# A change to a kernel

A Trainium2 kernel in Tile. Each change is traced through the code before it is run; then its result is given, and at the end why.

## The inputs

From the reference program:

~~~python
kernel_name = 'mk_conv_seq_d4_conv_nchw512_3b5af4'
~~~

The reference program's inputs, by name, type and shape:

~~~text
x: float32 [8, 512, 32, 32]
L0_conv_Wf: float32 [64, 512]
L0_conv_bf: float32 [64]
L0_conv_gamma_f: float32 [64]
L0_conv_beta_f: float32 [64]
L0_conv_Wg: float32 [64, 512]
L0_conv_bg: float32 [64]
L0_conv_gamma_g: float32 [64]
L0_conv_beta_g: float32 [64]
L0_conv_Wh: float32 [64, 512]
L0_conv_bh: float32 [64]
L0_conv_Wv: float32 [512, 64]
L0_conv_bv: float32 [512]
L1_conv_gamma: float32 [512]
L1_conv_beta: float32 [512]
L1_conv_wq: float32 [512, 512]
L1_conv_bq: float32 [512]
L1_conv_wk: float32 [512, 512]
L1_conv_bk: float32 [512]
L1_conv_wv: float32 [512, 512]
L1_conv_bv: float32 [512]
L1_conv_wp: float32 [512, 512]
L1_conv_bp: float32 [512]
L2_conv_W_w: float32 [384, 512]
L2_conv_W_b: float32 [384]
L2_conv_Z_w: float32 [512, 128]
L2_conv_bn_gamma: float32 [512]
L2_conv_bn_beta: float32 [512]
L2_conv_bn_mean: float32 [512]
L2_conv_bn_var: float32 [512]
L3_conv_rsign_bias: float32 [512]
L3_conv_W: float32 [512, 512]
L3_conv_bn_gamma: float32 [512]
L3_conv_bn_beta: float32 [512]
L3_conv_bn_mean: float32 [512]
L3_conv_bn_var: float32 [512]
L3_conv_pr_slope: float32 [512]
L3_conv_pr_shift: float32 [512]
L3_conv_pr_bias: float32 [512]
~~~

## The kernel

This version passes the check below. Parts that the changes do not touch are left out, as marked.

~~~python
from contextlib import ExitStack
import concourse.bass as bass
import concourse.tile as tile
from concourse import mybir
from concourse._compat import with_exitstack
from concourse.masks import make_identity
F32 = mybir.dt.float32
F16 = mybir.dt.float16
I32 = mybir.dt.int32
AF = mybir.ActivationFunctionType
ALU = mybir.AluOpType
AX = mybir.AxisListType
PSUM = bass.MemoryType.PSUM
P = 128
B = 8
C = 512
N = 1024
CC = C // P
NT = N // P
HF = 512
NH = N // HF
NTH = HF // P
MID = 64
NPAIR = B // 2
EPS = 1e-5
GROUP = 16
# ... lines 27 to 54 left out
COL = {n: 4 * i for i, n in enumerate(VEC512)}
COL.update({n: 4 * len(VEC512) + i for i, n in enumerate(VEC64)})
COL["L2_conv_W_b"] = 4 * len(VEC512) + len(VEC64)
NCOL = COL["L2_conv_W_b"] + 2
NSTEP = 11
GUARD = 1e20
RATIO = 8.0
PACK = 1026.0
ROUND = 1.5 * 2.0**23
EBUFS = 8
# ... lines 65 to 82 left out
):
    nc = tc.nc
    mm = nc.tensor.matmul
    const = ctx.enter_context(tc.tile_pool(name="const", bufs=1))
    wpool = ctx.enter_context(tc.tile_pool(name="weights", bufs=1))
    keep = ctx.enter_context(tc.tile_pool(name="keep", bufs=1))
    xpool = ctx.enter_context(tc.tile_pool(name="x", bufs=2))
    stat = ctx.enter_context(tc.tile_pool(name="stat", bufs=2))
    spin = ctx.enter_context(tc.tile_pool(name="spin", bufs=2))
    fpool = ctx.enter_context(tc.tile_pool(name="f", bufs=2))
    dram = ctx.enter_context(tc.tile_pool(name="dram", bufs=1, space=bass.MemoryType.DRAM))
    psum = {}
    def wide():
        return psum["wide"].tile([P, N], F32, tag="wide", name="wide")
    def quad():
        return psum["bank"].tile([P, 4, P], F32, tag="bank", name="quad")
    def bank():
        return psum["bank"].tile([P, HF], F32, tag="bank", name="bank")
    def psum_pools(stack, wides, banks):
        psum.clear()
        for name, n in (("wide", wides), ("bank", banks)):
            if n:
                psum[name] = stack.enter_context(
                    tc.tile_pool(name=f"{name}{n}", bufs=n, space=PSUM, reuse_waits="tile")
                )
    def load_x(b, split=False):
        t = xpool.tile([P, CC, N], F32, tag="x", name="xt")
        src = x[b].rearrange("(cc p) n -> p cc n", p=P)
        for cc in range(CC):
            for ns in [half(h) for h in range(NH)] if split and not cc else [slice(0, N)]:
                nc.sync.dma_start(out=t[:, cc, ns], in_=src[:, cc, ns])
        return t
    def half(i):
        return bass.ts(i, HF)
    def side(i):
        return slice(i * MID, (i + 1) * MID)
    sbw = {}
    def load_w(name, src, shape, pool=wpool, eng=nc.sync, tag=None):
        t = pool.tile(shape, F32, tag=tag or name, name=name)
        eng.dma_start(out=t, in_=src)
        sbw[name] = t
        return t
    early = ctx.enter_context(ExitStack())
    psum_pools(early, 2, 4)
    a1 = early.enter_context(tc.tile_pool(name="a1", bufs=1))
    fg = sbw["fg"] = a1.tile([P, CC, P], F32, tag="fg", name="fg")
    for cc in range(CC):
        nc.scalar.dma_start(out=fg[:, cc, :], in_=w_fg[:, cc, :])
    first = load_x(0, True)
    load_w("h", w_h, [P, CC, MID], a1, nc.scalar)
    ident = const.tile([P, P], F32, tag="ident", name="ident")
    make_identity(nc, ident)
    def block_ones(size, value, name):
        n = P // size
        member = const.tile([P, n], F32, tag=name + "_m", name=name + "_m")
        nc.vector.tensor_reduce(
            member, ident.rearrange("p (g j) -> p g j", j=size), AX.X, ALU.add
        )
        t = const.tile([P, n, size], F32, tag=name, name=name)
        nc.vector.tensor_scalar(
            t, member.unsqueeze(2).to_broadcast([P, n, size]), value, None, ALU.mult
        )
        return t.rearrange("p g j -> p (g j)")
    mask2 = block_ones(MID, 1.0, "mask2")
    gmat = block_ones(GROUP, 1.0 / GROUP, "gmat")
    fold = a1.tile([P, 2, MID], F32, tag="fold", name="fold")
# ... lines 149 to 152 left out
    ct = const.tile([P, NCOL], F32, tag="ct", name="ct")
    nc.scalar.dma_start(out=ct, in_=cols)
    bg_row = const.tile([P, P], F32, tag="bg_row", name="bg_row")
    bvc = const.tile([P, CC], F32, tag="bvc", name="bvc")
    bhc = const.tile([P, 1], F32, tag="bhc", name="bhc")
    wv2 = const.tile([P, C], F32, tag="wv2", name="wv2")
    for i in range(2):
        nc.gpsimd.dma_start(out=bhc[side(i), :], in_=rows[0:MID].rearrange("(p o) -> p o", o=1))
    def load_rows():
        nc.sync.dma_start(out=bg_row, in_=rows[MID + C :].partition_broadcast(P))
        nc.sync.dma_start(out=bvc, in_=rows[MID : MID + C].rearrange("(cc p) -> p cc", p=P))
        for i in range(2):
            nc.sync.dma_start(out=wv2[side(i), :], in_=w_v0)
    minus_half = const.tile([P, CC], F32, tag="minus_half", name="minus_half")
    nc.gpsimd.memset(minus_half, -0.5)
    quarters = const.tile([P, NSTEP], F32, tag="quarters", name="quarters")
    for s in range(NSTEP):
        nc.gpsimd.memset(quarters[:, s : s + 1], 0.25**s)
    def vec(name):
        return ct[:, COL[name] : COL[name] + CC]
    def col(name, i):
        return ct[:, COL[name] + i : COL[name] + i + 1]
    def rsqrt_eps(pool, var, n, name):
        v = pool.tile([P, n], F32, tag=name + "_v", name=name + "_v")
        r = pool.tile([P, n], F32, tag=name + "_r", name=name + "_r")
        e = pool.tile([P, n], F32, tag=name + "_e", name=name + "_e")
        nc.vector.tensor_scalar(v, var, EPS, None, ALU.add)
        nc.gpsimd.tensor_tensor(r, v, minus_half[:, 0:n], ALU.pow)
        nc.vector.tensor_tensor(e, r, r, ALU.mult)
        nc.vector.tensor_tensor(e, e, v, ALU.mult)
        nc.vector.tensor_scalar(e, e, -0.5, 1.5, ALU.mult, ALU.add)
        nc.vector.tensor_tensor(r, r, e, ALU.mult)
        return r
    f_dram = [dram.tile([P, HF], F32, name=f"f_dram{b}") for b in range(B)]
    gm = [keep.tile([P, 3, P], F32, tag=f"gm{j}", name=f"gm{j}") for j in range(NPAIR)]
    sw3 = wpool.tile([P, CC, C // 2], F16, tag="sw3", name="sw3")
    round3 = const.tile([P, 1], F32, tag="round3", name="round3")
    nc.gpsimd.memset(round3, ROUND)
    ps3 = const.tile([P, CC], F32, tag="ps3", name="ps3")
    pb3 = const.tile([P, CC], F32, tag="pb3", name="pb3")
    rb3 = const.tile([P, CC], F32, tag="rb3", name="rb3")
    sa3 = const.tile([P, CC], F32, tag="sa3", name="sa3")
    cb3 = const.tile([P, CC], F32, tag="cb3", name="cb3")
    nc3 = const.tile([P, CC], F32, tag="nc3", name="nc3")
    qb3 = const.tile([P, CC], F32, tag="qb3", name="qb3")
    inv2 = const.tile([P, CC], F32, tag="inv2", name="inv2")
    bb2 = const.tile([P, CC], F32, tag="bb2", name="bb2")
    wu = wpool.tile([P, CC, C], F32, tag="wu", name="wu")
    wo = wpool.tile([P, CC, C], F32, tag="wo", name="wo")
    bu = const.tile([P, CC], F32, tag="bu", name="bu")
    bo = const.tile([P, CC], F32, tag="bo", name="bo")
    bvo = const.tile([P, CC], F32, tag="bvo", name="bvo")
    su = wpool.tile([P, 3, 2, C // 2], F32, tag="su", name="su")
    so = wpool.tile([P, 3, 2, C // 2], F32, tag="so", name="so")
    order = [B - 2, B - 1] + list(range(B - 2))
    resident, pvs = {}, {}
    def evacuate(k, dst, ps, bias):
        if k % 2:
            nc.scalar.activation(dst, ps, AF.Identity, bias=bias)
        else:
            nc.vector.tensor_scalar(dst, ps, bias, None, ALU.add)
    def load_f(b):
        t = fpool.tile([P, HF], F32, tag="f", name="fb")
        nc.sync.dma_start(out=t, in_=f_dram[b])
        return t
    def weights0(b):
        rr = side(b % 2)
        ps = bank()
        mm(out=ps, lhsT=gm[b // 2][rr, 0, :], rhs=wv2[rr, :], start=True, stop=True)
        t = fpool.tile([P, C], F32, tag="pv", name="pv", bufs=2)
        if b % 2:
            nc.vector.tensor_copy(t, ps)
        else:
            nc.scalar.copy(t, ps)
        return t
    def quarters_of(t, rows, cols):
        return [t[:, rows[k], cols[m]] for m in range(2) for k in range(2)]
    def sums_of(a, more, queued=False):
        a11, a12, a21, a22 = a
        s1, s2, s4 = more
        tt = nc.vector.tensor_tensor
        first = tt(s1, a21, a22, ALU.add)
        if queued:
            tc.keep_in_program_order(first)
        tt(s2, s1, a11, ALU.subtract)
        tt(a21, a11, a21, ALU.subtract)
        tt(s4, a12, s2, ALU.subtract)
        return {"A11": a11, "A12": a12, "A22": a22, "S1": s1, "S2": s2, "S3": a21, "S4": s4}
    def differences_of(b, more):
        b11, b12, b21, b22 = b
        t1, t2, t4, t3 = (list(more) + [b12])[:4]
        tt = nc.vector.tensor_tensor
        tt(t1, b12, b11, ALU.subtract)
        tt(t2, b22, t1, ALU.subtract)
        tt(t3, b22, b12, ALU.subtract)
        tt(t4, b21, t2, ALU.subtract)
        return {"B11": b11, "B21": b21, "B22": b22, "T1": t1, "T2": t2, "T3": t3, "T4": t4}
    def seven(term, c11, c12, c21, c22, b1=None, b2=None, exp=None, then=None):
        def move(dst, ps, bias):
            if bias is None:
                nc.scalar.copy(dst, ps)
            else:
                nc.scalar.activation(dst, ps, AF.Identity, bias=bias)
        def plus(ps, bias, u, dst):
            if bias is None:
                nc.vector.tensor_tensor(dst, ps, u, ALU.add)
            else:
                nc.vector.scalar_tensor_tensor(dst, ps, bias, u, ALU.add, ALU.add)
        pa, va = term(None, "A11", "B11", True, False)
        nc.scalar.copy(c21, va)
        yield
        _, vb = term(None, "S2", "T2", True, True)
        plus(vb, None, c21, c21)
        yield
        pd, vd = term(None, "S3", "T3", True, False)
        plus(vd, None, c21, c22)
        yield
        pc, vc = term(None, "S1", "T1", True, False)
        move(c12, vc, b2)
        nc.gpsimd.tensor_tensor(c22, c22, c12, ALU.add)
        yield
        term(pa, "A12", "B21", False, True)
        if exp is None:
            move(c11, va, b1)
        else:
            nc.scalar.activation(c11, va, AF.Exp, scale=exp)
        yield
        term(pc, "S4", "B22", False, True)
        plus(vc, b1, c21, c12)
        yield
        term(pd, "A22", "T4", False, True)
        plus(vd, b2, c21, c21)
        if then is not None:
            then()
        yield
    def product_of(lt, rhs, view=None, parts=1):
        def term(ps, ka, kb, first, last):
            fresh = ps is None
            if fresh:
                ps = bank()
            w = HF // parts
            for q in range(parts):
                for k in range(2):
                    mm(
                        out=ps[:, q * w : (q + 1) * w],
                        lhsT=lt(ka, kb, q, k),
                        rhs=rhs(ka, kb, q, k),
                        start=first and q == 0 and k == 0,
                        stop=last and k == 1,
                        skip_group_check=True,
                    )
            return ps, ps if view is None else view(ps)
        return term
    weights = {}
    def enter(xt, f, pv):
        st = stat.tile([P, CC, NH, 6], F32, tag="st1", name="st1")
        mv = stat.tile([P, CC, 2], F32, tag="mv1", name="mv1")
        for oc in range(CC):
            banks = [bank() for h in range(NH)]
            for h, ps in enumerate(banks):
                mm(
                    out=ps,
                    lhsT=pv[side(h), bass.ts(oc, P)],
                    rhs=f[side(h), :],
                    start=True,
# ... lines 318 to 327 left out
        ps = bank()
        mean = stat.tile([P, CC], F32, tag="mean1", name="mean1")
        dev = stat.tile([P, CC], F32, tag="dev1", name="dev1")
        nc.vector.tensor_tensor(mv[:, :, 0], mv[:, :, 0], bo, ALU.subtract)
        mm(out=ps[:, 0:CC], lhsT=gmat, rhs=mv[:, :, 0], start=True, stop=True)
# ... lines 333 to 337 left out
        ps = bank()
        mm(out=ps[:, 0:CC], lhsT=gmat, rhs=dev, start=True, stop=True)
        sc = rsqrt_eps(stat, ps[:, 0:CC], CC, "r1")
        bi = stat.tile([P, CC], F32, tag="bi1", name="bi1")
# ... lines 342 to 348 left out
    def normal(env, xt, alone=False):
        sc, bi = norm
        ht = env["big"].tile([P, CC, N], F32, tag="h", name="h")
        for ns in [half(h) for h in range(NH)] if alone else [slice(0, N)]:
            for cc in range(CC):
                s1, b1 = sc[:, cc : cc + 1], bi[:, cc : cc + 1]
                hs, xs = ht[:, cc, ns], xt[:, cc, ns]
                if cc % 2 and not alone:
                    nc.scalar.activation(hs, xs, AF.Identity, bias=b1, scale=s1)
                else:
                    nc.vector.tensor_scalar(hs, xs, s1, b1, ALU.mult, ALU.add)
        return ht
    chunks = [slice(0, 2), slice(2, 4)]
    def split_h(env, ht):
        hs = env["big"].tile([P, 3, 2, HF], F32, tag="hs", name="hs")
        b = [ht[:, chunks[k], half(n)] for k in range(2) for n in range(2)]
        return differences_of(b, [hs[:, i] for i in range(3)])
    def make_u(env, hb, got):
        ut = env["big"].tile([P, CC, N], F32, tag="uv", name="ut")
        wa = weights["u"]
        def done():
            us = env["big"].tile([P, 3, 2, HF], F32, tag="us", name="us")
            got.append(
                sums_of(quarters_of(ut, chunks, [half(0), half(1)]), [us[:, i] for i in range(3)])
            )
        for i in range(2):
            term = product_of(
                lambda a, b, q, k: wa[a][:, k, bass.ts(i, P)],
                lambda a, b, q, k: hb[b][:, k, :],
            )
            yield from seven(
                term,
                ut[:, i, half(0)],
                ut[:, i, half(1)],
# ... lines 383 to 385 left out
                bu[:, 2 + i : 3 + i],
                then=done if i else None,
            )
    def make_v(hb, vt):
        wa = weights["o"]
        w = C // 2
        for i in range(0, NTH, 2):
            term = product_of(
                lambda a, b, q, k: hb[b][:, k, bass.ts(i + q, P)],
                lambda a, b, q, k: wa[a][:, k, :],
                lambda ps: ps.rearrange("p (q c) -> p q c", q=2),
                2,
            )
            lo, hi = slice(i, i + 2), slice(NTH + i, NTH + i + 2)
            yield from seven(
                term, vt[:, lo, 0:w], vt[:, hi, 0:w], vt[:, lo, w:], vt[:, hi, w:]
            )
    def scores1(env, hb, ua, es):
        scale = float(C) ** -0.5
        esum = env["small"].tile([P, N], F32, tag="esum", name="esum", bufs=1)
        for i in range(NTH):
            lo, hi = (env["e"].tile([P, N], F32, tag="e", name="e") for _ in range(2))
            es[i], es[NTH + i] = lo, hi
            term = product_of(
                lambda a, b, q, k: hb[b][:, k, bass.ts(i, P)],
                lambda a, b, q, k: ua[a][:, k, :],
            )
            yield from seven(
                term, lo[:, half(0)], hi[:, half(0)], lo[:, half(1)], hi[:, half(1)], exp=scale
            )
            nc.scalar.activation(lo[:, half(1)], lo[:, half(1)], AF.Exp, scale=scale)
            nc.scalar.activation(hi, hi, AF.Exp, scale=scale)
            if i == 0:
                nc.vector.tensor_tensor(esum, lo, hi, ALU.add)
            else:
                nc.vector.tensor_tensor(esum, esum, lo, ALU.add)
                nc.vector.tensor_tensor(esum, esum, hi, ALU.add)
        es.append(esum)
    def values1(env, xt, vt, es, r, more):
        tt = nc.vector.tensor_tensor
        small = env["small"]
        w = C // 2
        a11, a12, a21, a22 = quarters_of(
            vt, [slice(0, NTH), slice(NTH, NT)], [slice(0, w), slice(w, C)]
        )
        s2 = more[:, 0, :].rearrange("p (t c) -> p t c", c=w)
        t2 = more[:, 1:3, :].rearrange("p i (t n) -> p (i t) n", n=HF)
        e11, e12, e21, e22 = (
            [es[k * NTH + t][:, half(n)] for t in range(NTH)] for k in range(2) for n in range(2)
        )
        def group(ps, a, e, r_, first, last):
            for t in range(NTH):
                mm(
                    out=ps,
                    lhsT=a[:, t, bass.ts(r_, P)],
                    rhs=e[t],
                    start=first and t == 0,
                    stop=last and t == NTH - 1,
                    skip_group_check=True,
                )
        def scaled(dst, oc, h):
            nc.vector.tensor_tensor(dst, dst, r[:, h, :], ALU.mult)
            xs = xt[:, oc, half(h)]
            nc.gpsimd.tensor_tensor(xs, xs, dst, ALU.add)
        def temp(k):
            return small.tile([P, HF], F32, tag=("half_a", "half_b")[k], name="o_" + "ab"[k])
# ... lines 452 to 458 left out
        for i in range(2):
            group(pa[i], a11, e11, i, True, False)
            nc.scalar.copy(u[i], pa[i])
            yield
        tt(a11, s2, a11, ALU.add)
        for t in range(NTH):
            tt(e11[t], e22[t], t2[:, t, :], ALU.subtract)
        for i in range(2):
            group(pa[i], a12, e21, i, False, True)
            d = temp(1)
            tt(d, pa[i], r[:, 0, :], ALU.mult)
            xs = xt[:, i, half(0)]
            nc.gpsimd.tensor_tensor(xs, xs, d, ALU.add)
            yield
        tt(a12, a12, s2, ALU.subtract)
# ... lines 474 to 482 left out
        for i in range(2):
            group(pc[i], a11, e11, i, True, False)
            nc.scalar.copy(p5[i], pc[i])
            yield
        for i in range(2):
            group(pc[i], a12, e22, i, False, True)
            d = temp(i)
            tt(d, pc[i], u[i], ALU.add)
# ... lines 491 to 493 left out
        for i in range(2):
            group(pd[i], a21, e12, i, True, False)
            tt(p5[i], p5[i], u[i], ALU.add)
            tt(p5[i], pd[i], p5[i], ALU.add)
            scaled(p5[i], 2 + i, 1)
            yield
        for i in range(2):
            group(pd[i], a22, e21, i, False, True)
            tt(u[i], pd[i], u[i], ALU.add)
            scaled(u[i], 2 + i, 0)
            yield
    def project2(env, xt, made):
        big = env["big"]
        tpg = big.tile([P, 3, N], F32, tag="us", name="tpg")
        tt, pt = tpg[:, 0:1, :], tpg[:, 1:2, :]
        gt = tpg[:, 2, :].rearrange("p (t c) -> p t c", c=P)
        wa = weights["tp"]
        xb = differences_of(
            [xt[:, chunks[k], half(n)] for k in range(2) for n in range(2)],
            [env["e"].tile([P, 2, HF], F32, tag="e", name="xd") for i in range(4)],
        )
        term = product_of(lambda a, b, q, k: wa[a][:, k, :], lambda a, b, q, k: xb[b][:, k, :])
        yield from seven(
            term,
            tt[:, 0, half(0)],
            tt[:, 0, half(1)],
# ... lines 520 to 540 left out
    def close2(xt, att, h):
        for oc in range(CC):
            ps = bank()
            mm(out=ps, lhsT=sbw["z"][:, bass.ts(oc, P)], rhs=att, start=True, stop=True)
            xs = xt[:, oc, half(h)]
            nc.vector.tensor_tensor(xs, ps, xs, ALU.add)
    def leave(env, xt, dst, halves=range(NH), signs=None, stop=False):
        small = env["small"]
        for h in halves:
            sg = env["e"].tile([P, CC, HF], F16, tag="e", name="sg")
# ... lines 551 to 556 left out
            for j in range(CC // 2):
                both = env["e"].tile([P, 2, HF], F32, tag="e", name="both")
                y1, y2 = both[:, 0, :], both[:, 1, :]
                def product(lt):
                    ps = bank()
                    for cc in range(CC):
                        mm(
                            out=ps,
                            lhsT=lt[:, cc, bass.ts(j, P)],
                            rhs=sg[:, cc, :],
                            start=cc == 0,
                            stop=cc == CC - 1,
                        )
                    return ps
# ... lines 571 to 580 left out
                for y, ps, oc in ((y1, sums[0], j), (y2, sums[1], j + 2)):
# ... lines 582 to 584 left out
                    up = small.tile([P, HF], F32, tag="half_a", name="up3")
# ... lines 586 to 616 left out
    def unpacked(env):
        t = env["big"].tile([P, 2 * CC, N], F16, tag="h", name="signs")
        lo, hi = (t[:, i].rearrange("p (cc c) -> p cc c", c=C // 2) for i in range(2))
        near = env["big"].tile([P, 6, HF], F32, tag="hs", name="near")
        near = near[:, 0:2, :].rearrange("p i (cc c) -> p (i cc) c", c=C // 2)
        nc.vector.tensor_scalar(near, sw3, 1.0 / PACK, ROUND, ALU.mult, ALU.add)
        nc.vector.tensor_scalar(hi, near, ROUND, None, ALU.subtract)
        nc.vector.scalar_tensor_tensor(lo, hi, -PACK, sw3, ALU.mult, ALU.add)
        return lo, hi
    def count_bad(env):
        g = 2 * B * 4
        fine = env["small"].tile([g, NH, P], F32, tag="half_a", name="fine")
        other = env["small"].tile([g, NH, P], F32, tag="half_b", name="other")
        nbad = late.tile([g, 1], F32, tag="nbad", name="nbad")
# ... lines 631 to 643 left out
        ps = bank()
        mm(out=ps[0:1, 0:1], lhsT=nbad, rhs=ones2[0:g, 0:1], start=True, stop=True)
# ... lines 646 to 648 left out
    def channels(ap):
        return ap.rearrange("(cc p) n -> p cc n", p=P)
    def scores2(env, pt, tt, fill):
        es, esum = [], None
        for t in range(NT):
            e = env["e"].tile([P, N], F32, tag="e", name="e")
# ... lines 655 to 664 left out
            if t == 1:
                esum = env["small"].tile([P, N], F32, tag="esum", name="esum", bufs=1)
# ... lines 667 to 672 left out
    def inverse_sums(env, esum, row):
        ps = bank()
# ... lines 675 to 682 left out
        r = env["small"].tile([P, HF], F32, tag="rsum", name="rsum", bufs=1)
        nc.vector.reciprocal(r, ps)
        full = env["small"].tile([P, NH, HF], F32, tag="rfull", name="rfull", bufs=1)
# ... lines 686 to 694 left out
    def inverse_rows(env, esum, row):
        full = env["small"].tile([P, NH, HF], F32, tag="rfull", name="rfull", bufs=1)
        for h in range(NH):
            ps = bank()
            mm(out=ps, lhsT=ones2, rhs=esum[:, half(h)], start=True, stop=True)
            nc.vector.reciprocal(full[:, h, :], ps)
            nc.sync.dma_start(
                out=guard[4 * row : 4 * row + 4, h, :],
                in_=full[0:1, h, :].rearrange("o (a b) -> o a b", b=P),
            )
        return full
    def entering(n):
        b = order[n]
        f = load_f(b)
        def steps():
            while b // 2 not in ready:
                next(behind)
            if b % 2 == 0:
                for i in (b, b + 1):
                    pvs[i] = weights0(i)
            yield from enter(resident[b], f, pvs.pop(b))
        return steps()
    rest3 = []
    verdict = []
    def fast(env, n, hb, ua):
        b = order[n]
        xt = resident.pop(b)
        more = n + 1 < B
        ahead = iter(())
        count = [0]
        def chore(every):
            count[0] += 1
            if count[0] % every == 0:
                next(behind, None)
        es = [None] * NT
        for k, _ in enumerate(scores1(env, hb, ua, es)):
# ... lines 731 to 746 left out
        for _ in ahead:
            pass
        esum = es.pop()
        vt = env["big"].tile([P, NT, C], F32, tag="uv", name="vt")
        for k, _ in enumerate(make_v(hb, vt)):
# ... lines 752 to 754 left out
        scratch = env["big"].tile([P, 3, N], F32, tag="us", name="scratch")
        got = []
        steps = iter(())
        for k, _ in enumerate(values1(env, xt, vt, es, r, scratch)):
# ... lines 759 to 767 left out
        def fill(k=1):
            for _ in range(k):
                next(steps, None)
        made = []
        for k, _ in enumerate(project2(env, xt, made)):
            fill(k > 5)
        tt, pt, gt = made
        es, esum = scores2(env, pt, tt, lambda t: fill(t % 2))
        banks, r = [None, None], None
        def values2(h, ts):
# ... lines 778 to 787 left out
            if t == NT - 1:
                att = env["small"].tile([P, HF], F32, tag="half_b", name="att")
                nc.vector.tensor_tensor(att, banks[h], r[:, h, :], ALU.mult)
                return att
        dst = channels(out[b])
# ... lines 793 to 810 left out
        else:
# ... lines 812 to 826 left out
            next(after)
            next(count)
            for _ in after:
                pass
        return hb, got[0] if more else None
    def chain(j, split):
        ff, gg, gh = (gm[j][:, i, :] for i in range(3))
        tr = spin.tile([P, NSTEP + 1], F32, tag="tr", name="tr")
        def column(name):
            return spin.tile([P, 1], F32, tag=name, name=name)
        def products(a, at):
            ps = [bank()] if not split else [bank(), bank()]
            pa, pb = ps[0][:, 0:P], ps[-1][:, 0:P] if split else ps[0][:, P : 2 * P]
            mm(out=pa, lhsT=at, rhs=a, start=True, stop=True)
            mm(out=pb, lhsT=a, rhs=at, start=True, stop=True)
            return ps[0], pa, pb
        def evict(got, r=None, again=None, full=None):
            both, pa, pb = got
            cur = spin.tile([P, 2, P], F32, tag="cur", name="cur")
            parts = [(cur[:, 0], pa), (cur[:, 1], pb)]
            if not split:
                parts = [(cur.rearrange("p i c -> p (i c)"), both[:, 0 : 2 * P])]
            for i, (dst, ps) in enumerate(parts):
                if r is None:
                    if i or not split:
                        nc.scalar.copy(dst, ps)
                    else:
                        nc.vector.tensor_copy(dst, ps)
                elif i:
                    nc.scalar.activation(dst, ps, AF.Copy, scale=full)
                elif again is None:
                    nc.vector.tensor_scalar(dst, ps, r, None, ALU.mult)
                else:
                    nc.vector.tensor_scalar(dst, ps, r, again, ALU.mult, ALU.mult)
            return cur
        def diagonal(u, v):
            d = spin.tile([P, P], F32, tag="diag", name="diag", bufs=1)
            t = column("tj")
            nc.vector.tensor_tensor(d, u, v, ALU.mult)
            nc.vector.tensor_reduce(t, d, AX.X, ALU.add)
            return t
        def total(t, s):
            ps = bank()
            mm(out=ps[:, 0:1], lhsT=mask2, rhs=t, start=True, stop=True)
            nc.vector.tensor_copy(tr[:, s : s + 1], ps[:, 0:1])
# ... lines 872 to 878 left out
        root, half_ = column("root"), column("half_")
        nc.gpsimd.tensor_tensor(root, tr[:, 0:1], minus_half[:, 0:1], ALU.pow)
        nc.vector.tensor_tensor(half_, root, root, ALU.mult)
        nc.vector.tensor_tensor(half_, half_, tr[:, 0:1], ALU.mult)
# ... lines 883 to 885 left out
        for s in range(1, NSTEP + 1):
            cur = evict(products(cur[:, 0], cur[:, 1]))
            yield
            got = products(cur[:, 0], cur[:, 1])
            if t is None:
                cur = evict(got)
            else:
                total(t, s - 1)
                r, r2, r4 = column("r"), column("r2"), column("r4")
# ... lines 895 to 902 left out
        ln = spin.tile([P, NSTEP], F32, tag="ln", name="ln")
# ... lines 904 to 922 left out
    def chains():
        for j in rest:
            yield from chain(j, False)
    behind = chains()
    env = {}
    a2 = early.enter_context(tc.tile_pool(name="a2", bufs=2))
    fs, gs = ([a1.tile([P, HF], F32, tag=f"{n}{b}", name=f"{n}{b}") for b in range(B)] for n in "fg")
    ht_pair = [a1.tile([P, NT, P], F32, tag=f"ht{j}", name=f"ht{j}") for j in range(NPAIR)]
    st = a1.tile([P, 2, B, 6], F32, tag="st", name="st")
    def turn(b, src, dst, k):
        tp = quad()
        for i in range(4):
            nc.tensor.transpose(tp[:, i, :], src[:, bass.ts(i, P)], ident)
        to = dst.rearrange("p (h t) c -> p h t c", t=4)[:, :, :, side(b % 2)]
        tp = tp.rearrange("p t (h c) -> p h t c", c=MID)
        if k:
            nc.scalar.copy(to, tp)
        else:
            nc.vector.tensor_copy(to, tp)
    def sign_weights():
        w3 = sbw["w3"]
        sign = a1.tile([P, CC, C], F16, tag="sign", name="sign")
        absw = a1.tile([P, 2, C], F32, tag="absw", name="absw")
        for cc in range(CC):
            nc.scalar.activation(sign[:, cc, :], w3[:, cc, :], AF.Sign)
            nc.scalar.activation(absw[:, min(cc, 1), :], w3[:, cc, :], AF.Abs)
            if cc:
                nc.vector.tensor_tensor(absw[:, 0, :], absw[:, 0, :], absw[:, 1, :], ALU.add)
        lo, hi = sign[:, :, 0 : C // 2], sign[:, :, C // 2 :]
        nc.vector.scalar_tensor_tensor(sw3, hi, PACK, lo, ALU.mult, ALU.add)
        return absw[:, 0, :]
    def scale_signs(total):
        ones = a1.tile([P, 1], F32, tag="ones", name="ones")
        nc.vector.memset(ones, 1.0)
        ps = bank()
        for oc in range(CC):
            mm(
                out=ps[:, oc : oc + 1],
                lhsT=total[:, bass.ts(oc, P)],
                rhs=ones,
                start=True,
                stop=True,
            )
        a = rsqrt_eps(a1, vec("L3_conv_bn_var"), CC, "r3")
        nc.vector.tensor_tensor(a, a, vec("L3_conv_bn_gamma"), ALU.mult)
        nc.vector.tensor_tensor(cb3, a, vec("L3_conv_bn_mean"), ALU.mult)
        nc.vector.tensor_tensor(cb3, vec("L3_conv_bn_beta"), cb3, ALU.subtract)
        nc.vector.tensor_tensor(cb3, cb3, vec("L3_conv_pr_shift"), ALU.subtract)
        nc.vector.scalar_tensor_tensor(sa3, ps[:, 0:CC], 1.0 / C, a, ALU.mult, ALU.mult)
        a = rsqrt_eps(a1, vec("L2_conv_bn_var"), CC, "r2")
        nc.vector.tensor_tensor(inv2, a, vec("L2_conv_bn_gamma"), ALU.mult)
        nc.vector.tensor_tensor(bb2, inv2, vec("L2_conv_bn_mean"), ALU.mult)
        nc.vector.tensor_tensor(bb2, vec("L2_conv_bn_beta"), bb2, ALU.subtract)
        nc.vector.tensor_tensor(rb3, vec("L3_conv_rsign_bias"), bb2, ALU.add)
        nc.vector.tensor_tensor(cb3, cb3, bb2, ALU.add)
        slope = vec("L3_conv_pr_slope")
        nc.vector.tensor_scalar(ps3, slope, -1.0, 1.0, ALU.mult, ALU.add)
        nc.vector.tensor_tensor(pb3, slope, cb3, ALU.mult)
        nc.vector.tensor_tensor(pb3, pb3, vec("L3_conv_pr_bias"), ALU.add)
        nc.vector.tensor_scalar(nc3, cb3, -1.0, None, ALU.mult)
        nc.vector.tensor_tensor(qb3, cb3, vec("L3_conv_pr_bias"), ALU.add)
    def scale_z():
        rep = a1.tile([P, CC, P], F32, tag="absw", name="rep")
        nc.vector.tensor_copy(rep, inv2.unsqueeze(2).to_broadcast([P, CC, P]))
        ps = bank()
        for oc in range(CC):
            mm(out=ps[:, bass.ts(oc, P)], lhsT=rep[:, oc, :], rhs=ident, start=True, stop=True)
        nc.vector.tensor_tensor(sbw["z"], sbw["z"], ps, ALU.mult)
    nat = {}
    def natural(name, tag):
        t = nat[name] = a1.tile([P, CC, C], F32, tag=tag, name="nat_" + name)
        for i in range(CC // 2):
            tp = wide().rearrange("p (o c j) -> p o c j", o=2, j=P)
            for k in range(2):
                for cc in range(CC):
                    nc.tensor.transpose(
                        tp[:, k, cc, :], sbw[name][:, cc, bass.ts(2 * i + k, P)], ident
                    )
            dst = t[:, 2 * i : 2 * i + 2, :].rearrange("p o (c j) -> p o c j", j=P)
            nc.scalar.copy(dst[:, 0], tp[:, 0])
            nc.vector.tensor_copy(dst[:, 1], tp[:, 1])
            yield
    later = {
        1: [("w3", w_3, a1)],
        2: [("q", w_q, a1)],
        3: [("k", w_k, a1)],
        4: [("v", w_v, a1)],
        6: [("z", w_z, wpool), ("tpg", w_tpg, wpool)],
    }
    shapes = {"z": [P, C], "tpg": [P, CC, 3 * P]}
    w0 = [sbw["fg"][:, :, 0:MID], sbw["fg"][:, :, MID:], sbw["h"]]
    last = None
    for b in range(B):
        xt = load_x(b) if b else first
        for name, src, pool in later.get(b, ()):
            load_w(name, src, shapes.get(name, [P, CC, C]), pool)
# ... lines 1019 to 1023 left out
        def products(i, cc):
            for h in range(NH):
                mm(
                    out=banks[i][side(h), :],
                    lhsT=w0[i][:, cc, :],
                    rhs=xt[:, cc, half(h)],
                    start=cc == 0,
                    stop=cc == CC - 1,
                )
# ... lines 1033 to 1036 left out
        for i in range(3):
            if b == B - 1 and i == 2:
                for _ in natural("q", "w3"):
                    pass
            if b or i == 2:
                for cc in range(CC):
                    products(i, cc)
            if i == 0:
                nc.scalar.copy(fs[b], banks[i])
                nc.vector.bn_stats(st[:, 0, b, :], fs[b])
            elif i == 1:
                nc.vector.tensor_copy(gs[b], banks[i])
                nc.vector.bn_stats(st[:, 1, b, :], gs[b])
                if last is not None:
                    turn(last[0], last[1], ht_pair[last[0] // 2], 0)
        hraw = a2.tile([P, HF], F32, tag="hraw", name="hraw")
        nc.scalar.activation(hraw, banks[2], AF.Identity, bias=bhc)
        last = b, hraw
        if b == 3:
            total3 = sign_weights()
        if b == 5:
            scale_signs(total3)
    def product(lt, rhs, dst, vector):
        for i in range(CC // 2):
            ps = wide()
            for k in range(2):
                for oc in range(CC):
                    mm(
                        out=ps[:, half(k)],
                        lhsT=lt[:, oc, bass.ts(2 * i + k, P)],
                        rhs=rhs[:, oc, :],
                        start=oc == 0,
                        stop=oc == CC - 1,
                    )
                    if k == 0 or oc < CC - 1:
                        yield
            to = dst[:, 2 * i : 2 * i + 2, :].rearrange("p o c -> p (o c)")
            if i % 2 and vector:
                nc.vector.tensor_copy(to, ps)
            else:
                nc.scalar.copy(to, ps)
            yield
    def biases():
        for w, rhs, dst in (
            (nat["k"], [col("L1_conv_bq", k) for k in range(CC)], bu),
            (sbw["p"], [bvc[:, k : k + 1] for k in range(CC)], bo),
        ):
            for i in range(CC):
                ps = bank()
                for k in range(CC):
                    mm(
                        out=ps[:, 0:1],
                        lhsT=w[:, k, bass.ts(i, P)],
                        rhs=rhs[k],
                        start=k == 0,
                        stop=k == CC - 1,
                    )
                if dst is bu:
                    nc.vector.tensor_copy(bu[:, i : i + 1], ps[:, 0:1])
                else:
                    nc.vector.tensor_tensor(
                        bo[:, i : i + 1], ps[:, 0:1], col("L1_conv_bp", i), ALU.add
                    )
                yield
        nc.vector.tensor_tensor(bvo, bo, vec("L0_conv_bv"), ALU.add)
    def gram(j, i, lt, rhs):
        ps = wide()
        for t in range(NT):
            mm(
                out=ps[:, 0:P],
                lhsT=lt[:, t, :],
                rhs=rhs[:, t, :],
                start=t == 0,
                stop=t == NT - 1,
            )
            if t == NT // 2 - 1:
                yield
        nc.vector.tensor_tensor(gm[j][:, i, :], ps[:, 0:P], mask2, ALU.mult)
        yield
    def turned_pair(j):
        ft = a2.tile([P, NT, P], F32, tag="ft", name="ft")
        gt = a2.tile([P, NT, P], F32, tag="gt", name="gt")
        for src, dst in ((fs, ft), (gs, gt)):
            for i in range(2):
                turn(2 * j + i, src[2 * j + i], dst, i)
            yield ft, gt
    def grams(j):
        for ft, gt in turned_pair(j):
            yield
        for i, lt, rhs in ((0, ft, ft), (1, gt, gt), (2, ht_pair[j], gt)):
            yield from gram(j, i, lt, rhs)
    def relu(b, i):
        t = (fs, gs)[i][b]
        nc.scalar.activation(t, t, AF.Relu, bias=bi0[:, i : i + 1], scale=sc0[:, i : i + 1])
        if i == 0:
            nc.sync.dma_start(out=f_dram[b], in_=t)
    mv = a1.tile([P, 2, 2], F32, tag="mv", name="mv")
    mean = a1.tile([P, 2], F32, tag="mean", name="mean")
    dev = a1.tile([P, 2], F32, tag="dev", name="dev")
    for i in range(2):
        nc.vector.bn_aggr(mv[:, i, :], st[:, i, :, :])
    nat_k = natural("k", "q")
    next(nat_k)
    turn(last[0], last[1], ht_pair[last[0] // 2], 0)
    ps = bank()
    mm(out=ps[:, 0:2], lhsT=fold, rhs=mv[:, :, 0], start=True, stop=True)
# ... lines 1143 to 1146 left out
    ps = bank()
    mm(out=ps[:, 0:2], lhsT=fold, rhs=dev, start=True, stop=True)
    sc0 = rsqrt_eps(a1, ps[:, 0:2], 2, "r0")
    bi0 = a1.tile([P, 2], F32, tag="bi0", name="bi0")
    m0 = a1.tile([P, 2], F32, tag="m0", name="m0")
# ... lines 1152 to 1157 left out
    nc.vector.tensor_tensor(bi0, bi0, beta, ALU.add)
    jl = order[0] // 2
    for i in range(2):
        for k in range(2):
            relu(2 * jl + k, i)
    next(nat_k)
    def sums_u():
        a11, a12, a21, a22 = quarters_of(wu, chunks, cols2)
        s1, s2, s4 = (su[:, i] for i in range(3))
        weights["u"] = {
            "A11": a11, "A12": a12, "A22": a22, "S1": s1, "S2": s2, "S3": a21, "S4": s4
        }
        for args in (
            (s1, a21, a22, ALU.add),
            (s2, s1, a11, ALU.subtract),
            (a21, a11, a21, ALU.subtract),
            (s4, a12, s2, ALU.subtract),
        ):
            nc.vector.tensor_tensor(*args)
            yield
    cols2 = [slice(0, C // 2), slice(C // 2, C)]
    def filler():
        yield from natural("v", "k")
        load_w("p", w_p, [P, CC, C], a1, tag="v")
        yield from product(nat["q"], nat["k"], wu, True)
        yield from gram(jl, 2, ht_pair[jl], gtl)
        scale_z()
        yield
        between = biases()
        sums = sums_u()
        for j in rest:
            for _ in grams(j):
                next(sums, None)
                yield
                if next(between, "end") != "end":
                    yield
        yield from product(nat["v"], sbw["p"], wo, False)
    todo = filler()
    for _ in range(5):
        next(todo)
    for ftl, gtl in turned_pair(jl):
        pass
    for i, t in ((0, ftl), (1, gtl)):
        for _ in gram(jl, i, t, t):
            pass
    relus = iter([(2 * j + k, i) for j in rest for i in range(2) for k in range(2)])
    with tc.manual_schedule(engines={mybir.EngineType.PE}):
        steps = entering(0)
        for k, _ in enumerate(chain(jl, True)):
            for _ in range(2 - k % 2 if k <= 2 * NSTEP else 4):
                next(todo, None)
            for args in (next(relus, None),):
                if args:
                    relu(*args)
        for k in range(CC + 2):
            next(steps)
            for _ in range(3 if k < CC else 5):
                next(todo, None)
        for _ in todo:
            pass
    early.close()
    late = ctx.enter_context(tc.tile_pool(name="late", bufs=1, reuse_waits="tile"))
    ones2 = late.tile([P, P], F32, tag="ones2", name="ones2")
    nc.vector.memset(ones2, 1.0)
    guard = late.tile([2 * B * 4, NH, P], F32, tag="guard", name="guard")
    bad = late.tile([1, 1], I32, tag="bad", name="bad")
    sp = late.tile([P, 3, 2, P], F32, tag="sp", name="sp")
    with ExitStack() as main:
        psum_pools(main, 0, 8)
        big = main.enter_context(tc.tile_pool(name="big", bufs=1, reuse_waits="tile"))
        epool = main.enter_context(tc.tile_pool(name="epool", bufs=EBUFS))
        small = main.enter_context(tc.tile_pool(name="small", bufs=3))
# ... lines 1230 to 1232 left out
        for _ in make_u(env, hb, got):
# ... lines 1234 to 1237 left out
    def attention(env, scores, scale, apply):
        at = None
        for t in range(NT):
            ps = wide()
            scores(ps, t)
            small = env["small"]
            top = small.tile([P, 1], F32, tag="top", name="top")
            tot = small.tile([P, 1], F32, tag="tot", name="tot")
            e = env["e"].tile([P, N], F32, tag="e", name="e")
# ... lines 1247 to 1251 left out
            if t % NTH == 0:
                at = env["big"].tile([P, NT, HF], F32, tag="at", name="at")
            for q in range(NT // 4):
                tp = bank().rearrange("p (i c) -> p i c", c=P)
                for i in range(4):
                    nc.tensor.transpose(tp[:, i, :], e[:, bass.ts(4 * q + i, P)], ident)
                dst = at[:, bass.ts(q, 4), bass.ts(t % NTH, P)]
                if q % 2:
                    nc.scalar.copy(dst, tp)
                else:
                    nc.vector.tensor_copy(dst, tp)
            if t % NTH == NTH - 1:
                apply(t // NTH, at)
    def general(env, xt, b, dst):
        for _ in enter(xt, load_f(b), weights0(b)):
            pass
        ht = normal(env, xt)
        ut = env["big"].tile([P, CC, N], F32, tag="u", name="u")
        vt = env["big"].tile([P, NT, C], F32, tag="v", name="v")
        for oc in range(CC):
            for h in range(NH):
                ps = bank()
                for cc in range(CC):
                    mm(
                        out=ps,
                        lhsT=wu[:, cc, bass.ts(oc, P)],
                        rhs=ht[:, cc, half(h)],
                        start=cc == 0,
# ... lines 1280 to 1282 left out
        for t in range(NT):
            ps = bank()
            for cc in range(CC):
                mm(
                    out=ps,
                    lhsT=ht[:, cc, bass.ts(t, P)],
                    rhs=wo[:, cc, :],
                    start=cc == 0,
                    stop=cc == CC - 1,
                )
            nc.vector.tensor_copy(vt[:, t, :], ps)
        def rows1(ps, t):
            for h in range(NH):
                for cc in range(CC):
                    mm(
                        out=ps[:, half(h)],
                        lhsT=ut[:, cc, bass.ts(t, P)],
                        rhs=ht[:, cc, half(h)],
                        start=cc == 0,
                        stop=cc == CC - 1,
                    )
        def apply1(h, at):
            for oc in range(CC):
                ps = bank()
                for t in range(NT):
                    mm(
                        out=ps,
                        lhsT=vt[:, t, bass.ts(oc, P)],
                        rhs=at[:, t, :],
                        start=t == 0,
# ... lines 1313 to 1318 left out
        for _ in project2(env, xt, made):
            pass
        tt, pt, gt = made
        def rows2(ps, t):
            for h in range(NH):
                mm(
                    out=ps[:, half(h)],
                    lhsT=tt[:, 0, bass.ts(t, P)],
                    rhs=pt[:, 0, half(h)],
                    start=True,
                    stop=True,
                )
        def apply2(h, at):
            ps = bank()
            for t in range(NT):
                mm(out=ps, lhsT=gt[:, t, :], rhs=at[:, t, :], start=t == 0, stop=t == NT - 1)
            att = env["small"].tile([P, HF], F32, tag="half_a", name="att")
            nc.scalar.copy(att, ps)
            close2(xt, att, h)
        attention(env, rows2, float(P) ** -0.5, apply2)
        for _ in leave(env, xt, dst):
            pass
    with tc.If(verdict[0] > 0):
        with (
            ExitStack() as stack,
            tc.tile_pool(name="gbig", bufs=1) as big,
            tc.tile_pool(name="gepool", bufs=4) as epool,
            tc.tile_pool(name="gsmall", bufs=2) as small,
# ... lines 1347 to 1354 left out
def kernel(**inputs):
    import numpy as np
    import concourse.bacc as bacc
    from concourse.bass_utils import run_bass_kernel_spmd
    def turned(w):
        o, i = w.shape
        return np.ascontiguousarray(w.T.reshape(i // P, P, o).transpose(1, 0, 2))
# ... lines 1362 to 1379 left out
    }
    nc = bacc.Bacc("TRN2", target_bir_lowering=False, num_devices=1)
    args = [
        nc.dram_tensor(f"in_{n}", v.shape, mybir.dt.from_np(v.dtype), kind="ExternalInput").ap()
        for n, v in given.items()
    ]
    args.append(nc.dram_tensor("out_0", (B, C, N), F32, kind="ExternalOutput").ap())
# ... lines 1387 to 1391 left out
~~~

## The check

Each version is built for the chip and then run in the instruction-level simulator with its race detector on. The run must end, and the outputs must be finite and agree with the reference within bounds. A version can fail by a data race, a semaphore race, a deadlock, NaN or inf, wrong values, a read of memory that it has not written, or a refusal by the build. The simulator fills memory that was never written with NaN and refuses most reads of bytes that still belong to an earlier tile. Tile gives a tile its slot at its first write; tiles of one tag take their slots in the order in which the code first writes them, while other ready work may be reordered; a deadlock over slots is found when the kernel is built. The race detector takes semaphore waits and drains, with what follows from them, as order. Queue order serves between TensorE's matmuls and transposes, except in the row-tile case below; on another engine it does not order a compute instruction's write after an earlier compute instruction's read, whatever the distance. It also counts as data races, when nothing orders them, two engines on one PSUM bank and 32-partition quadrant, reads included; two matmuls from different row tiles of one tiling mode into one bank and quadrant; and two Pool instructions in which different Q7 cores both read or both write the same 16 partitions, the cores being counted from each operand's start partition. A wait on an engine's compute instruction covers its earlier compute instructions. Most reads of SBUF or PSUM bytes last written under another tensor's name are refused, padding included.

## Change 1, to the kernel above

~~~diff
--- before.py
+++ after.py
@@ -227,10 +227,10 @@
         return t
     def quarters_of(t, rows, cols):
         return [t[:, rows[k], cols[m]] for m in range(2) for k in range(2)]
-    def sums_of(a, more, queued=False):
+    def sums_of(a, more, queued=False, eng=nc.vector):
         a11, a12, a21, a22 = a
         s1, s2, s4 = more
-        tt = nc.vector.tensor_tensor
+        tt = eng.tensor_tensor
         first = tt(s1, a21, a22, ALU.add)
         if queued:
             tc.keep_in_program_order(first)
@@ -238,10 +238,10 @@
         tt(a21, a11, a21, ALU.subtract)
         tt(s4, a12, s2, ALU.subtract)
         return {"A11": a11, "A12": a12, "A22": a22, "S1": s1, "S2": s2, "S3": a21, "S4": s4}
-    def differences_of(b, more):
+    def differences_of(b, more, eng=nc.vector):
         b11, b12, b21, b22 = b
         t1, t2, t4, t3 = (list(more) + [b12])[:4]
-        tt = nc.vector.tensor_tensor
+        tt = eng.tensor_tensor
         tt(t1, b12, b11, ALU.subtract)
         tt(t2, b22, t1, ALU.subtract)
         tt(t3, b22, b12, ALU.subtract)
@@ -285,12 +285,12 @@
         if then is not None:
             then()
         yield
-    def product_of(lt, rhs, view=None, parts=1):
+    def product_of(lt, rhs, view=None, parts=1, source=bank, width=HF):
         def term(ps, ka, kb, first, last):
             fresh = ps is None
             if fresh:
-                ps = bank()
-            w = HF // parts
+                ps = source()
+            w = width // parts
             for q in range(parts):
                 for k in range(2):
                     mm(
@@ -1056,26 +1056,28 @@
             total3 = sign_weights()
         if b == 5:
             scale_signs(total3)
-    def product(lt, rhs, dst, vector):
-        for i in range(CC // 2):
-            ps = wide()
-            for k in range(2):
-                for oc in range(CC):
-                    mm(
-                        out=ps[:, half(k)],
-                        lhsT=lt[:, oc, bass.ts(2 * i + k, P)],
-                        rhs=rhs[:, oc, :],
-                        start=oc == 0,
-                        stop=oc == CC - 1,
-                    )
-                    if k == 0 or oc < CC - 1:
-                        yield
-            to = dst[:, 2 * i : 2 * i + 2, :].rearrange("p o c -> p (o c)")
-            if i % 2 and vector:
-                nc.vector.tensor_copy(to, ps)
-            else:
-                nc.scalar.copy(to, ps)
-            yield
+    cols2 = [slice(0, C // 2), slice(C // 2, C)]
+    def blocks(lt, rhs, s_to, t_to):
+        a = sums_of(quarters_of(lt, chunks, cols2), s_to, eng=nc.gpsimd)
+        b = [rhs[:, chunks[k], cols2[n]] for k in range(2) for n in range(2)]
+        return a, differences_of(b, t_to, eng=nc.gpsimd)
+    def product(ab, dst):
+        a, b = ab
+        def parts():
+            while True:
+                t = wide()
+                for h in range(2):
+                    yield t[:, h * HF : h * HF + C // 2]
+        source = parts()
+        for i in range(2):
+            term = product_of(
+                lambda ka, kb, q, k: a[ka][:, k, bass.ts(i, P)],
+                lambda ka, kb, q, k: b[kb][:, k, :],
+                source=lambda: next(source),
+                width=C // 2,
+            )
+            lo, hi = dst[:, i, :], dst[:, 2 + i, :]
+            yield from seven(term, lo[:, cols2[0]], lo[:, cols2[1]], hi[:, cols2[0]], hi[:, cols2[1]])
     def biases():
         for w, rhs, dst in (
             (nat["k"], [col("L1_conv_bq", k) for k in range(CC)], bu),
@@ -1175,23 +1177,32 @@
         ):
             nc.vector.tensor_tensor(*args)
             yield
-    cols2 = [slice(0, C // 2), slice(C // 2, C)]
     def filler():
+        t3 = a1.tile([P, 2, C // 2], F32, tag="absw", name="t3")
+        qk = blocks(
+            nat["q"], nat["k"], [so[:, i] for i in range(3)], [su[:, i] for i in range(3)] + [t3]
+        )
         yield from natural("v", "k")
         load_w("p", w_p, [P, CC, C], a1, tag="v")
-        yield from product(nat["q"], nat["k"], wu, True)
+        yield from product(qk, wu)
         yield from gram(jl, 2, ht_pair[jl], gtl)
         scale_z()
         yield
         between = biases()
         sums = sums_u()
+        free = a1.tile([P, 3, 2, C // 2], F32, tag="w3", name="free")
+        vp = None
         for j in rest:
             for _ in grams(j):
                 next(sums, None)
                 yield
                 if next(between, "end") != "end":
                     yield
-        yield from product(nat["v"], sbw["p"], wo, False)
+                elif vp is None:
+                    vp = blocks(
+                        nat["v"], sbw["p"], [so[:, i] for i in range(3)], [free[:, i] for i in range(3)]
+                    )
+        yield from product(vp, wo)
     todo = filler()
     for _ in range(5):
         next(todo)
~~~

### Trace

1. The hunks in order.
- `sums_of`, `differences_of`: gain `eng=nc.vector`; no buffer changes.
- `product_of`: gains `source=bank, width=HF`; the PSUM tile and column width become arguments.
- `product`: replaced by `cols2` (moved up), `blocks` (Pool sums into given views) and a `product(ab, dst)` built on `seven`. Each new term takes half of a `wide()` tile, 256 of that bank's 512 columns.
- `filler`: adds `t3` (tag "absw") and `free` (tag "w3"), borrows `so` and `su`, builds `qk` first and `vp` once `biases` has ended.

2. Defaults. `eng=nc.vector` is evaluated when the inner functions are defined, after `nc = tc.nc`. Old callers keep VectorE, `bank` and 512 columns. `chunks` and `cols2` precede `blocks` and `sums_u`. Closed.

3. Pool operands. `tt(s1, a21, a22, ALU.add)` now runs on GpSimd with [P, 2, 256] F32 SBUF views starting at partition 0. The Trainium skill's PSUM page bars Pool from PSUM; no operand of `blocks` is PSUM. In `seven`, `nc.gpsimd.tensor_tensor(c22, c22, c12, ALU.add)` works on parts of `wu` or `wo`, also SBUF. Legal.

4. Is an operand overwritten while something else still needs it? `sums_of` overwrites a21 of `nat["q"]`; after `qk` only the product reads `nat["q"]`. For `differences_of`, `more` has four entries, so `t1, t2, t4, t3` are su0, su1, su2 and `t3`, and `nat["k"]` stays intact for `biases`. For `vp`, `more` has three entries, so t3 is b12 and `sbw["p"]` is overwritten. `biases` reads `sbw["p"]`; it yields 4 + 4 = 8 times, and its ninth call returns "end". Each `grams(j)` yields 2 + 3·2 = 8 times, and `rest` is the pairs other than `jl`, three of four, so there are 24 trips. `vp` is built on trip 9, once, after the last read by `biases`. Closed.

5. Tags. "absw": the old `absw` is last read in `scale_signs` at b = 5, `t3` is first written in `blocks`, and `rep` in `scale_z` after `product(qk, wu)`. "w3": `nat_q` is last read in the same product, and `free` is written on trip 9. `free` takes 3·2·256·4 = 6144 bytes against 8192 for `nat_q`; `t3` takes 2048 against 4096. No pool grows. `su` is written by `sums_u` only after the qk product has been traced, and `so` serves qk first, then vp. The order of first writes agrees with the order of last reads.

6. Is the algebra sized right? `w = width // parts` is 256, `a[ka][:, k, bass.ts(i, P)]` covers i = 0, 1 within 256 columns, and `lo, hi = dst[:, i, :], dst[:, 2 + i, :]` gives the two row chunks, each cut by `cols2`. The lambdas read `i` while its trip of the generator runs. Each accumulator has a bank of its own, since `t[:, h * HF : ...]` puts h = 0 and h = 1 into different banks, so a `start` in one does not clear the other. Closed.

7. How many `wide` slots does a new product hold? `psum_pools(early, 2, 4)` gives two wide slots of two banks each, and four single banks. One pass of `seven` asks for four fresh accumulators:
- yield 1: `pa, va = term(None, "A11", "B11", True, False)` takes W1, first half;
- yield 2: `term(None, "S2", "T2", True, True)` takes W1, second half;
- yield 3: `pd, vd = term(None, "S3", "T3", True, False)` takes W2, first half;
- yield 4: `pc, vc = term(None, "S1", "T1", True, False)` takes W2, second half;
- yield 5: `term(pa, "A12", "B21", False, True)` and the copy to c11, the last access of W1;
- yields 6 and 7: pc and pd finish, the last accesses of W2.
So both slots are occupied from yield 3, and W1 cannot be released before yield 5. In the second pass W3 and W4 follow the releases of W1 and W2. Taken alone this fits.

8. Does another wide request fall between yield 3 and yield 5? The driver runs `for _ in range(5): next(todo)`. Trip 1: `blocks`, then natural("v") i = 0. Trip 2: natural i = 1. Trip 3: the load of "p" and yield 1 (W1). Trip 4: yield 2. Trip 5: yield 3 (W2 first written). The next lines are `turned_pair(jl)`, which uses `quad()` from the bank pool, then:
`for i, t in ((0, ftl), (1, gtl)): for _ in gram(jl, i, t, t): pass`.
`gram` opens with `ps = wide()` and writes `ps[:, 0:P]`. This is W3, traced while W1 still has its A12·B21 matmuls and its copy to come, and W2 its pc and pd work.
In the earlier product the same five trips opened only one wide tile: three yields were three of the eight matmuls into a single `ps`. The second slot then served both grams in turn.

9. Can the scheduler bring the rest of pa ahead of the gram? Outside a manual section other ready work may be reordered, so the question is whether yield 5 is free to come first. Yields 4 and 5 are drawn by `next(todo, None)` inside `with tc.manual_schedule(engines={mybir.EngineType.PE})`, in the body of `for k, _ in enumerate(chain(jl, True))`, after chain's first yield. Chain works on `ff, gg, gh = (gm[j][:, i, :] for i in range(3))`. The two grams write `gm[jl]` entries 0 and 1 through `tensor_tensor(gm[j][:, i, :], ps[:, 0:P], mask2, ALU.mult)`. Chain's matmuls before its first yield therefore need the grams, and on PE they precede yield 5.

10. The opening lines of `chain` (872 to 878 and 883 to 885) are left out, so what precedes its first yield is not printed in full. The visible body derives `tr` and the squarings from `cur`, and no other source than ff and gg is in sight. Should a yield come before any matmul, k = 0 would draw two trips, yields 4 and 5, and W1 could be freed. That needs the unseen lines to yield before any work, and it needs the manual block to be free to run ahead of earlier PE code.

11. The cycle then reads: gram(jl, 0) waits for a wide slot; the slot waits for the release of W1; the release waits for `term(pa, "A12", "B21", ...)`; on PE that stands behind chain's matmuls; those wait for `gm[jl]`, written from the gram's own PSUM tile. W2 offers no way out, since its last accesses come later still. This is the fault.

12. Remaining places. `gram(jl, 2, ...)` comes after the whole product, with no wide accumulator open. The final `product(vp, wo)` follows the last gram. The `entering(0)` steps use the bank pool. None of these adds a fault.

13. Weighing. Aliasing, tags, operand legality and indices close. The two-slot wide pool does not: the driver stops the new product after three of its seven steps, with both slots held, and then asks for a third wide tile whose result the next PE work needs. A slot deadlock is found while building, ahead of any value or race. The remaining doubt is the unseen head of `chain`. The forecast is a deadlock.

Verdict before the run: it deadlocks (chance of passing: 6 in 100).

### Result

The version deadlocked.

~~~text
DeadlockException: Deadlock detected!
Tile xt_2734 (needed by I-2735, InstDMACopy from kernel.py::113) is waiting for a slot of tag 'x' of pool 'x' (bufs=2); all of that tag's slots are held by xt_513, xt_561.
Tile rep_969 (needed by I-970, InstTensorCopy from kernel.py::986) is waiting for a slot of tag 'absw' of pool 'a1' (bufs=1); all of that tag's slots are held by t3_692.
Tile free_986 (needed by I-1273, InstTensorTensor from kernel.py::245) is waiting for a slot of tag 'w3' of pool 'a1' (bufs=1); all of that tag's slots are held by nat_q_595.
Tile wide_763 (needed by I-764, InstMatmult from kernel.py::1107) is waiting for a slot of tag 'wide' (without tag= or offset=, a tile's tag is its name) of pool 'wide2' (bufs=2); all of that tag's slots are held by wide_726, wide_733.
Tile fb_2780 (needed by I-2781, InstDMACopy from kernel.py::216) is waiting for a slot of tag 'f' of pool 'f' (bufs=2); all of that tag's slots are held by fb_1721, fb_785.
If the tiles on a line above must be live at the same time, raise bufs= for their tag or give some of them another tag.
  line 1398, in kernel: with tile.TileContext(nc) as tc:
~~~

## Trying a fix

Steps 7 to 11 found it. In the `wide2` line (bufs=2), wide_726 and wide_733 are W1 and W2, and the waiting wide_763, first written by I-764 at line 1107, is the third tile, `gram`'s. The lines for rep_969 and free_986 show t3_692 and nat_q_595 still held by the stalled product. Driving one step less leaves W2 to the grams.

~~~diff
--- before.py
+++ after.py
@@ -1205,5 +1205,5 @@
         yield from product(vp, wo)
     todo = filler()
-    for _ in range(5):
+    for _ in range(4):
         next(todo)
     for ftl, gtl in turned_pair(jl):
~~~

Four trips stop after W1's second half, so both early grams use the other slot in turn, and yield 3 is traced behind them. Of 14 product steps two come early; `gram(jl, 2, ...)` ends on inner draw 14, against 15 in the passing kernel, and `bo` is complete on inner draw 31. Remaining risks are a second fault that the build stop hid, such as a Pool ordering race, and rounding of the seven-product weights ahead of the signs. Chance of passing: 75 in 100.

The patched version passed the check.

The pass confirms that four trips leave one wide slot free for both early grams. The patch cures the fault and keeps the whole change; it gives up tracing S3·T3 ahead of those grams, so that step now stands behind them. The run does not show how the left-out head of `chain` orders PE work, nor prove the draw counts; the patched version was not run on a chip.

## Why change 1 failed

Rule: a slot is freed only after its tile's last access, so an accumulator left open across a generator's yields counts against `bufs` until its closing accesses run. With every slot so held, a further request on the tag deadlocks when those closing accesses are ordered behind work that needs the requested tile. This comes from the code and the message.

In the passing kernel the old `product` kept one `wide()` tile open across its yields, with all its matmuls and then one copy on it. The five trips therefore paused with one slot taken, and the early grams had the second slot in turn.

On a chip. The build stops while the instructions are being ordered, so no program exists and nothing reaches a chip.

The trace in hindsight. Steps 7 and 8 decided it: the slots and trips recount as written, and the message bears them out.

Step 13 says "three of its seven steps", but `product` runs `seven` for i = 0 and 1, so it has 14 yields; three of the first pass's seven had run.

Steps 9 and 10 rested on left-out lines of `chain` for the PE order. The first result settles that no early yield there freed a slot; that chain's matmuls are the edge which closes the cycle is likely, but not shown by the printed lines.

No second fault showed. The patched version leaves `blocks`, the shared tags and the Pool operands of steps 3 to 6 as they were, and passes.

To carry over. When a generator that is advanced a fixed number of trips comes to hold more PSUM tiles open across its yields, count the slots held where the driver pauses it, and check, for every request on that tag made before it resumes, whether the accesses that free a slot can still run ahead of it.
